# A change to a kernel

A Trainium2 kernel in raw Bass. Each change is traced through the code before it is run; then its result is given, and at the end why.

## The inputs

From the reference program:

~~~python
kernel_name = 'mk_prb_d1_jaxref_r8_12c2d6'
~~~

The reference program's inputs, by name, type and shape:

~~~text
L0_attn_hidden_states: float32 [4, 512, 512]
L0_attn_Wq: float32 [4096, 512]
L0_attn_Wk: float32 [1024, 512]
L0_attn_Wv: float32 [1024, 512]
L0_attn_Wo: float32 [512, 4096]
L0_attn_Wg: float32 [4096, 512]
L0_attn_Win: float32 [32, 512]
L0_attn_dt_bias: float32 [32]
L0_attn_A_log_bias: float32 [32]
L0_attn_gnorm_w: float32 [128]
L0_ffn_router_w: float32 [512, 16]
L0_ffn_router_b: float32 [16]
L0_ffn_router_bias: float32 [16]
L0_ffn_ew1: float32 [16, 512, 128]
L0_ffn_eb1: float32 [16, 128]
L0_ffn_ew2: float32 [16, 512, 128]
L0_ffn_eb2: float32 [16, 128]
L0_ffn_ew3: float32 [16, 128, 512]
L0_ffn_eb3: float32 [16, 512]
L0_ffn_sw1: float32 [512, 256]
L0_ffn_sb1: float32 [256]
L0_ffn_sw2: float32 [512, 256]
L0_ffn_sb2: float32 [256]
L0_ffn_sw3: float32 [256, 512]
L0_ffn_sb3: float32 [512]
~~~

## The kernel

This version passes the check below. Parts that the changes do not touch are left out, as marked.

~~~python
from contextlib import ExitStack
import numpy as np
import concourse.bass as bass
from concourse import mybir
F32 = mybir.dt.float32
F32R = mybir.dt.float32r
I32 = mybir.dt.int32
ALU = mybir.AluOpType
ACT = mybir.ActivationFunctionType
AX = mybir.AxisListType
P = 128
HID = 512
KC = HID // P
H, KV, D = 32, 8, 128
HG = H // KV
B, L = 4, 512
NCH = L // P
HALVES = 2
ROWS = B // HALVES
NT = ROWS * NCH
NTA = HALVES * NT
TOK = NT * P
E, GROUPS = 16, 4
# ... lines 24 to 27 left out
LN_EPS = 1e-5
# ... lines 29 to 35 stand in the diff
XQ = 6
CONSTS = 15
CONST_DMAS = 10
RT = E + E * E + MT
def build(nc, x, order, wq, wg, wkv, wo, wlog, dtb, alog, gnw, rb, rbias, ws1, wm, brow, b1, b2, rtab, cos, sin,
          gdram, xnd, xts, coefd, rld, bdram, slotmap, part, osd, out):
    ctx = ExitStack()
    with ctx:
        place = {}
        def sb(name, shape, dt=F32):
# ... lines 46 to 48 left out
        def as_f32(name):
            offset, shape = place[name]
            return nc.alloc_sbuf_tensor_at(name + "_f32", shape, F32, offset=offset)
        def pb(name):
            return ctx.enter_context(nc.psum_tensor(name, [P, 512], F32))
        gate = sb("gate", [P, HG, 512])
        yb = sb("yb", [P, NCH, 512])
# ... lines 56 to 61 left out
        coef = sb("coef", [P, 4, NT, H])
# ... lines 63 to 74 left out
        wgh = sb("wgh", [P, KC, 512], F32R)
        wgl = sb("wgl", [P, KC, 512], F32R)
        woh = sb("woh", [P, HG, 512], F32R)
        wol = sb("wol", [P, HG, 512], F32R)
        wkvh = sb("wkvh", [P, KC, 256], F32R)
        wkvl = sb("wkvl", [P, KC, 256], F32R)
        stage = sb("stage", [P, 2, 512])
        qh = sb("qh", [P, HG, 512], F32R)
        ql = sb("ql", [P, HG, 512], F32R)
        kh = sb("kh", [P, 512], F32R)
        kl = sb("kl", [P, 512], F32R)
        knh = sb("knh", [P, 3, P], F32R)
        knl = sb("knl", [P, 3, P], F32R)
        vh = sb("vh", [P, 512], F32R)
# ... lines 89 to 91 left out
        t2 = sb("t2", [P, 2, 512])
        y2 = sb("y2", [P, 512])
        rs = sb("rs", [P, NCH, 512])
        zh = sb("zh", [P, 512], F32R)
        zl = sb("zl", [P, 512], F32R)
        gbc = sb("gbc", [P, 2, 512])
        gm = sb("gm", [P, 2, 512])
        wfh = sb("wfh", [P, 512], F32R)
        wfl = sb("wfl", [P, 512], F32R)
        st = sb("st", [P, 512])
        sth = sb("sth", [P, 512], F32R)
        stl = sb("stl", [P, 512], F32R)
        vwh = sb("vwh", [P, 512], F32R)
        vwl = sb("vwl", [P, 512], F32R)
        cosb = sb("cosb", [P, 512])
        sinb = sb("sinb", [P, 512])
        ones = sb("ones", [P, P])
        ident = sb("ident", [P, P])
        upper = sb("upper", [P, P])
# ... lines 111 to 113 left out
        dtbb = sb("dtbb", [P, H])
        nA = sb("nA", [P, H])
        rbb = sb("rbb", [P, E])
# ... lines 117 to 120 left out
        rstd = sb("rstd", [P, NTA])
        lneps = sb("lneps", [P, 1])
        rmseps = sb("rmseps", [P, 1])
        one = sb("one", [P, 1])
        def flat(t):
# ... lines 126 to 140 stand in the diff
        shift = zhf[:, 192:192 + NTA]
# ... lines 142 to 154 stand in the diff
            return gate[:, t - NT, :] if t < NT + 4 else yb[:, t - NT - 4, :]
        def xt_group(g):
            if g < NT // 4:
                ts = slice(g * L, (g + 1) * L)
# ... lines 159 to 192 left out
        HH = [kh[:], vh[:], zh[:], wfh[:]]
        HL = [kl[:], vl[:], zl[:], wfl[:]]
        FW = [(wqfh, wqfl), (wgfh, wgfl)]
# ... lines 196 to 216 left out
        PJ = [pb("PJ0"), pb("PJ1")]
        SC, TR, YI, YE, CS, OU = [pb(n) for n in ("SC", "TR", "YI", "YE", "CS", "OU")]
        LG = [SC, YI]
        TB = [PJ[0], PJ[1], OU, YE]
# ... lines 221 to 224 left out
        DN = [[OU, YE, YI, SC], [YI, SC, YI, SC]]
        MX, MU, MH, MO = [PJ[0], PJ[1]], [TR, CS], SC, [OU, YE]
        def sem(name):
            return ctx.enter_context(nc.semaphore(name))
        per_step = dict(
            proj=10, tr=2, score=4, cstate=3, yinter=3, yintra=4, ssq=4, oproj=4,
            vraw=1, ropehi=5, vhi=1, knhi=1, dec=4, expg=3, vwhi=3, whi=4, sthi=3, tanh=4, ysq=4, ssqc=4,
            rsln=1, rms=1, zhi=4,
            coef=1, roperd=5, rope=5, q3lo=1, knlo=1, wsc=4, wlo=4, vwlo=3, stt=3, stlo=3, yt=3, y=4, gated=4, u=4, z=4, accd=4,
            ropelo=4, vlo=1, gmask=4, zlo=4,
        )
        LAGGED = {"oproj", "rsln", "rms", "zhi", "z", "accd", "zlo"}
        S = {k: sem("s_" + k) for k in per_step}
        const_in = sem("const_in")
# ... lines 239 to 248 left out
        wsplit_lo = sem("wsplit_lo")
        gb_in = [sem("gb_in0"), sem("gb_in1")]
        g_out = sem("g_out")
        dseq = sem("dve_chain")
        aseq = sem("act_chain")
# ... lines 254 to 256 left out
        xt_made = sem("xt_made")
# ... lines 258 to 264 stand in the diff
        lt_copied = sem("lt_copied")
        wl_hi = sem("wl_hi")
        wl_lo = sem("wl_lo")
        logits = sem("logits")
        to_act = sem("to_act")
        to_dve = sem("to_dve")
        g_made = sem("g_made")
        cums = sem("cums")
        gcum_made = sem("gcum_made")
        gtr = sem("gtr")
# ... lines 275 to 281 stand in the diff
        rtb_in = sem("rtb_in")
# ... lines 283 to 299 left out
        u_hi = sem("u_hi")
# ... lines 301 to 307 stand in the diff
        m3_hi = sem("m3_hi")
        m3_lo = sem("m3_lo")
# ... lines 310 to 319 left out
        m_dn = sem("m_dn")
# ... lines 321 to 347 left out
        def hold(eng, semaphore, count):
            eng.wait_ge(semaphore, count)
            eng.sem_inc(passed, 1)
        def wkvflat(t, j):
            return t[:, 2 * j:2 * j + 2, :].rearrange("p a b -> p (a b)")
# ... lines 353 to 356 left out
        def z_lo(pool, at, c, hi=zh, lo=zl):
            at.wait("zhi", c + 1)
            nc.gpsimd.tensor_tensor(lo[:], yb[:, c, :], hi[:].bitcast(F32), ALU.subtract).then_inc(S["zlo"], 1)
# ... lines 360 to 371 stand in the diff
            xv = x.rearrange("h t p n -> p (h t) n")
# ... lines 373 to 385 left out
            for t in range(NTA + 1):
                if t > NT:
                    hold(sp, xt_lo, t)
                    for k in range(2):
                        w = ((qh, ql), (woh, wol))[(t - 1 - NT) // 4][k]
                        sp.dma_start(xts[k, :, t - 1 - NT, :], plain(w[:, (t - 1) % 4, :])).then_inc(
# ... lines 392 to 417 stand in the diff
                    at = At(sp, s, half)
# ... lines 419 to 431 left out
                    def att_piece(j, src):
                        piece(half, (6 + kv * 14 + j, j % 2), src)
                    def row(w, k, j):
                        return w[bass.ds(k, 1), j].rearrange("o p n -> (o p) n")
                    if b == 0:
# ... lines 437 to 454 stand in the diff
                        att_piece(4, row(wo, kv, 0))
                        att_piece(5, row(wo, kv, 1))
# ... lines 457 to 557 left out
        def _(pool):
            g = nc.gpsimd
            made = [0]
            def link(ins):
                made[0] += 1
                ins.then_inc(const_made, 1)
                pool.wait_ge(const_made, made[0])
# ... lines 565 to 592 left out
            def step(half, kv, b, first=False):
# ... lines 594 to 597 left out
                    def gmasked(c):
                        pool.wait_ge(gb_in[c % 2], (s * 2 + c // 2 + 1) * 16)
                        if c < 2:
                            at.before("wlo", c + 3)
                        else:
                            at.wait("wlo", c - 1)
                        g.tensor_tensor(gm[:, c % 2, :].rearrange("p (h i) -> p h i", h=HG),
                                        gbc[:, c % 2, :].rearrange("p (h i) -> p h i", h=HG),
                                        amask[:].unsqueeze(1).broadcast_to([P, HG, P]),
                                        ALU.add).then_inc(S["gmask"], 1)
                    def rope_lo(i, hi, lo):
                        at.wait("ropehi", i + 1)
                        g.tensor_tensor(lo, t2[:, (5 * b + i) % 2, :], hi.bitcast(F32),
                                        ALU.subtract).then_inc(S["ropelo"], 1)
                    def v_lo():
                        at.wait("vhi", 1)
                        g.tensor_tensor(vl[:], vf[:], vh[:].bitcast(F32), ALU.subtract).then_inc(S["vlo"], 1)
                    def weight_lo(i):
                        if b == 0:
                            w_lo(i, wgh[:, i, :], wgl[:, i, :])
# ... lines 618 to 633 stand in the diff
                        weight_lo(1)
                        gmasked(0)
                        rope_lo(0, kh[:], kl[:])
# ... lines 637 to 722 left out
        def _(act):
            a = nc.scalar
            def split_hi(half, n, hi_out):
                act.wait_ge(stg[n[1]], ((piece_base(half) + n[0] - n[1]) // 2 + 1) * 16)
                a.activation(hi_out, stage[:, n[1], 0:hi_out.shape[-1]], ACT.Copy).then_inc(wsplit_hi, 1)
            for dst, src in ((cosb[:], cos), (sinb[:], sin), (dtbb[:], dtb.partition_broadcast(P)),
                             (nA[:], alog.partition_broadcast(P)), (rbb[:], rb.partition_broadcast(P)),
                             (rbiasb[:], rbias.partition_broadcast(P)), (gn[:], gnw), (b1t[:], b1), (b2t[:], b2),
# ... lines 731 to 736 stand in the diff
                    ln_std, 1)
# ... lines 738 to 747 stand in the diff
                a.activation(xt_parts(t)[0], TB[t % 4][:].rearrange("p (k n) -> p k n", k=KC),
                             ACT.Copy).then_inc(xt_hi, 1)
# ... lines 750 to 787 stand in the diff
                at.wait("rsln", 1)
                a.activation(rs[:], rs[:], ACT.Exp, scale=-0.5).then_inc(S["rms"], 1)
            def z_hi(at, c, hi=zh):
# ... lines 791 to 796 left out
            def step(half, kv, b, first=False):
# ... lines 798 to 803 left out
                        def rope_hi(i, hi):
                            at.wait("rope", i + 1)
                            a.activation(hi, t2[:, (5 * b + i) % 2, :], ACT.Copy).then_inc(S["ropehi"], 1)
                        def decay(c):
                            at.wait("gmask", c + 1)
                            for h in range(HG):
                                gv = gm[:, c % 2, h * P:(h + 1) * P]
                                ins = a.activation(gv, gv, ACT.Exp, bias=head(0, c, h))
                            ins.then_inc(S["dec"], 1)
# ... lines 813 to 824 left out
                        def weight_hi(i):
                            if b == 0:
                                w_hi(i, wgh[:, i, :])
                            else:
                                w_hi(4 + i, woh[:, i, :])
# ... lines 830 to 834 left out
                        def v_hi():
                            at.wait("tr", 1)
                            a.activation(vf[:], TR[:], ACT.Copy)
                            a.activation(vh[:], TR[:], ACT.Copy).then_inc(S["vhi"], 1)
                        def kn_hi():
                            at.wait("tr", 2)
# ... lines 841 to 885 stand in the diff
                            if not first:
# ... lines 887 to 899 left out
                        for c in range(NCH):
# ... lines 901 to 904 left out
                            if c < 3:
# ... lines 906 to 913 left out
                                a.activation(sth[:], st[:], ACT.Copy).then_inc(S["sthi"], 1)
                                if b == 1:
# ... lines 916 to 921 stand in the diff
                                if c == 1 and first and half == 0:
                                    act.wait_ge(cf_out, 32)
                                a.activation(rs[:, c - 1, :], TR[:], ACT.Copy).then_inc(S["ssqc"], 1)
# ... lines 925 to 961 left out
            a.activation(sm, sm, ACT.Exp).then_inc(rexp, 1)
            h_hi(0, 1)
# ... lines 964 to 970 stand in the diff
# ... lines 971 to 974 left out
            def w12_hi(k):
# ... lines 976 to 980 left out
# ... lines 981 to 987 stand in the diff
                a.activation(mxh[k % 2], MX[k % 2][:].rearrange("p (k n) -> p k n", k=KC), ACT.Copy).then_inc(mx_hi, 1)
            def evict(i):
                act.wait_ge(m_dn, i + 1 + 4)
# ... lines 991 to 1034 left out
        def _(pe):
            def mm3(out_, a_hi, a_lo, b_hi, b_lo, first, last):
# ... lines 1037 to 1049 stand in the diff
                pe.wait_ge(xt_lo, 4 * g + 4)
# ... lines 1051 to 1056 left out
            def turn_logits(g):
                pe.wait_ge(lt_copied, g + 1)
                for i in range(4):
                    o = (g % 2 * 4 + i) * LW
                    ins = nc.tensor.transpose(LG[g // 2][:, o:o + LW], lturned[g][:, i * P:(i + 1) * P],
                                              ident[0:LW, 0:LW])
                if g % 2:
                    ins.then_inc(logits, 1)
# ... lines 1065 to 1067 left out
            for g in range(4):
                for t in (4 * g + 4, 4 * g + 5):
# ... lines 1070 to 1089 stand in the diff
                    at.wait("zlo", c + 1)
# ... lines 1091 to 1099 left out
            def step(half, kv, b, first=False):
# ... lines 1101 to 1163 left out
                        if first and half == 0:
                            turn_logits(3)
                        at.before("gated", 4)
# ... lines 1167 to 1172 stand in the diff
                        at.before("ssqc", 4)
# ... lines 1174 to 1179 stand in the diff
                        for i in range(3):
                            ins = nc.tensor.transpose(TR[:, i * P:(i + 1) * P], t2[:, (5 * b) % 2, i * P:(i + 1) * P],
                                                      ident[:])
                        ins.then_inc(S["tr"], 1)
# ... lines 1184 to 1195 stand in the diff
                            out_proj(at, 0)
                        if b == 0:
# ... lines 1198 to 1203 stand in the diff
                        for c in range(NCH):
# ... lines 1205 to 1253 left out
            def first_ups(half):
# ... lines 1255 to 1258 left out
                pe.wait_ge(wsplit_lo, shared_base(half) + 4 + 2)
                at.before("ssqc", 4)
                at.before("stt", 3)
# ... lines 1262 to 1276 stand in the diff
            flush(0)
# ... lines 1278 to 1348 left out
        def _(dve):
# ... lines 1350 to 1352 left out
            def link(ins):
                n[0] += 1
                ins.then_inc(dseq, 1)
                dve.wait_ge(dseq, n[0])
            def bc(ap, shape, axis):
                return ap.unsqueeze(axis).broadcast_to(shape)
# ... lines 1359 to 1361 left out
            def aggregate(r):
                ts = LN_GROUPS[r]
# ... lines 1364 to 1369 stand in the diff
                    ln_rstd, 1)
            def low_parts(t):
                dve.wait_ge(xt_hi, t + 1)
# ... lines 1373 to 1384 stand in the diff
                low_parts(t)
# ... lines 1386 to 1443 stand in the diff
                v.scalar_tensor_tensor(yb[:, c, :], yb[:, c, :], gn[:, 0:1], rs[:, c, :], ALU.mult,
                                       ALU.mult).then_inc(S["z"], 1)
# ... lines 1446 to 1449 left out
            def step(half, kv, b, first=False):
# ... lines 1451 to 1491 left out
                        def head_coefs():
                            v.tensor_copy(hcoef[:, b],
                                          coef[:, :, b * NCH:(b + 1) * NCH, bass.ds(kv * HG, HG)]).then_inc(S["coef"], 1)
                            at.wait("coef", 1)
                        def v_rows():
                            at.wait("proj", 2)
                            at.before("ssq", 4)
                            v.tensor_copy(y2[:], PJ[1][:]).then_inc(S["vraw"], 1)
                        def gated(c):
                            at.wait("tanh", c + 1)
# ... lines 1502 to 1526 stand in the diff
                            rope(2, 1)
# ... lines 1528 to 1542 left out
                        for c in range(NCH):
# ... lines 1544 to 1546 left out
                            v.tensor_tensor(wfl[:], gm[:, c % 2, :], wfh[:].bitcast(F32),
                                            ALU.subtract).then_inc(S["wlo"], 1)
                            if c < 3:
                                if half == 1 and c == 0 and b == 1:
# ... lines 1551 to 1558 stand in the diff
                                at.wait("cstate", c + 1)
                                if c == 0:
                                    v.tensor_copy(st[:], CS[:]).then_inc(S["stt"], 1)
# ... lines 1562 to 1684 left out
            def route_ranks():
                link(v.tensor_tensor(prod, m12, over_picks(pos), ALU.mult))
                summed(rr, prod)
# ... lines 1688 to 1823 left out
        wg=by_group(att["Wg"], HG * D),
# ... lines 1825 to 1841 left out
    def scratch(name, shape, dt=F32):
        return nc.dram_tensor(name, shape, dt, kind="Internal").ap()
# ... lines 1844 to 1856 left out
~~~

## The check

Each version is built for the chip and then run in the instruction-level simulator with its race detector on. The run must end, and the outputs must be finite and agree with the reference within bounds. A version can fail by a data race, a semaphore race, a deadlock, NaN or inf, wrong values, a read of memory that it has not written, or a refusal by the build. The simulator fills memory that was never written with NaN and refuses most reads of bytes that still belong to an earlier tile.

## Change 1, to the kernel above

~~~diff
--- before.py
+++ after.py
@@ -29,7 +29,7 @@
 MASKED = -1e30
 LW = H + E
 STEPS = KV * ROWS
-LN_GROUPS = [slice(0, 2), slice(2, 4), slice(4, 8), slice(8, 16)]
+LN_GROUPS = [slice(0, 2), slice(2, 4), slice(4, 6), slice(6, 8), slice(8, 12), slice(12, 16)]
 HALF_PIECES = 6 + 14 * KV + 4
 SECOND_BASE = 120
 PW = 3 * 512 // 4
@@ -126,15 +126,16 @@
             return t[:].rearrange("p a b -> p (a b)")
         def plain(t):
             return t.bitcast(F32)
-        zhf, zlf, qhf, wghf, wglf, wohf, wolf, wfhf, wflf, vwhf, vwlf = [
-            as_f32(name) for name in ("zh", "zl", "qh", "wgh", "wgl", "woh", "wol", "wfh", "wfl", "vwh", "vwl")]
+        zhf, zlf, qhf, wghf, wglf, wohf, wolf, wfhf, wflf, vwhf, vwlf, khf, klf, sthf, stlf = [
+            as_f32(name) for name in ("zh", "zl", "qh", "wgh", "wgl", "woh", "wol", "wfh", "wfl", "vwh", "vwl", "kh",
+                                      "kl", "sth", "stl")]
         gflat, rflat, gmflat = flat(gate), flat(rs), flat(gm)
         wgfh, wgfl, wqfh, wqfl = flat(wgh), flat(wgl), flat(wqh), flat(wql)
-        xring = [t2[:, 0, :], t2[:, 1, :], gbc[:, 0, :], gbc[:, 1, :]]
+        xring = [t2[:, 0, :], t2[:, 1, :], gbc[:, 0, :], gbc[:, 1, :], st[:], y2[:]]
         wlh = wgfh[:, 0:KC * LW].rearrange("p (k n) -> p k n", k=KC)
         wll = wgfl[:, 0:KC * LW].rearrange("p (k n) -> p k n", k=KC)
         wlraw = rflat[:, 0:KC * LW].rearrange("p (k n) -> p k n", k=KC)
-        brraw = gmflat[0:E + 1, 0:768]
+        brraw = nc.alloc_sbuf_tensor_at("brraw", [P, 1024], F32, offset=place["vh"][0])[0:E + 1, 0:768]
         brh, brl = wgfh[0:E + 1, 1024:1792], wgfl[0:E + 1, 1024:1792]
         bst = zhf[:, 0:6 * NTA].rearrange("p (t n) -> p t n", t=NTA)
         mv = zhf[:, 128:128 + 2 * NTA].rearrange("p (t n) -> p t n", t=NTA)
@@ -142,13 +143,19 @@
         lturned = [t[0:LW, :] for t in (wfhf, wflf, vwhf, vwlf)]
         def tokens_heads(t):
             return t.rearrange("p (t n) -> p t n", t=NTA)
-        zz, ee, uu, ll = [tokens_heads(gate[:, j, :]) for j in range(4)]
-        dd, gg = [tokens_heads(yb[:, j, :]) for j in range(2)]
-        gcum = yb[:, 2, :]
+        def tokens_half(t):
+            return t.rearrange("p (t n) -> p t n", t=NT)
+        def two(t):
+            return tokens_half(t[:, 0:NT * H]), tokens_half(t[:, NT * H:2 * NT * H])
+        places = ((sthf[:], stlf[:], khf[:]), (gate[:, 0, :], gate[:, 1, :], yb[:, 0, :]))
+        zz, ee = zip(*[two(p[0]) for p in places])
+        uu, ll = zip(*[two(p[1]) for p in places])
+        dd, gg = zip(*[two(p[2]) for p in places])
+        gcum = (klf[:, 0:NT * H], yb[:, 1, 0:NT * H])
         rlog = zlf[:, 0:NTA * E].rearrange("p (t n) -> p t n", t=NTA)
-        cf = [tokens_heads(rs[:, k, :]) for k in range(4)]
         cfall = rs[:].rearrange("p k (t n) -> p k t n", t=NTA)
-        gT = gmflat[:, 0:512].rearrange("p (a b) -> p a b", a=4)
+        cf = [[tokens_half(rs[:, k, r * NT * H:(r + 1) * NT * H]) for k in range(4)] for r in range(HALVES)]
+        gT = [w.rearrange("p (a b) -> p a b", a=2) for w in (gmflat[:, 0:256], yb[:, 2, 0:256])]
         def xtile(t):
             if t < NT:
                 return acc[:, t, :]
@@ -258,7 +265,9 @@
         xt_tr = sem("xt_tr")
         xt_hi = sem("xt_hi")
         xt_lo = sem("xt_lo")
-        xn_out = [sem(f"xn_out{j}") for j in range(4)]
+        m3_in, m3_from = [sem("m3_in0"), sem("m3_in1")], 32
+        xn_out = [sem(f"xn_out{j}") for j in range(4)] + m3_in
+        xn_all = [16 * 3] * 4 + [16 * 2] * 2
         mb_in, mb_from = [sem(f"mb_in{j}") for j in range(4)], 32
         xts_out = [sem(f"xts_out{j}") for j in range(4)] + mb_in
         lt_made = sem("lt_made")
@@ -275,7 +284,7 @@
         gt_copied = sem("gt_copied")
         rl_made = sem("rl_made")
         cf_made = sem("cf_made")
-        cf_copied = sem("cf_copied")
+        wq_free = sem("wq_free")
         cf_out = sem("cf_out")
         b3_in = sem("b3_in")
         rt_in = sem("rt_in")
@@ -301,7 +310,6 @@
         u_lo = sem("u_lo")
         u_down = sem("u_down")
         u_add = sem("u_add")
-        m3_in = [sem("m3_in0"), sem("m3_in1")]
         mx_in = [sem(f"mx_in{j}") for j in range(4)]
         m12_hi = sem("m12_hi")
         m12_lo = sem("m12_lo")
@@ -360,12 +368,6 @@
         block = ctx.enter_context(nc.Block())
         @block.sync
         def _(sp):
-            for name, n in per_step.items():
-                sp.sem_inc(S[name], n)
-            sp.sem_inc(wsplit_lo, 2)
-            sp.sem_inc(m12_lo, 2)
-            sp.sem_inc(m3_lo, 2)
-            sp.sem_inc(m_dn, 4)
             def piece(half, n, src):
                 hold(sp, wsplit_lo, piece_base(half) + n[0] + 1)
                 sp.dma_start(stage[:, n[1], 0:src.shape[-1]], src).then_inc(stg[n[1]], 16)
@@ -392,26 +394,22 @@
                             xts_out[t - 1 - NT], 16)
                 if t < NTA:
                     hold(sp, xt_made, t + 1)
-                    sp.dma_start(xnd[t], xring[t % 4]).then_inc(xn_out[t % 4], 16)
-                if t in (4, 6, 8, 10):
-                    n = t // 2
+                    sp.dma_start(xnd[t], xring[t % 6]).then_inc(xn_out[t % 6], 16)
+                if t in (6, 7, 11, 12):
+                    n = {6: 2, 7: 3, 11: 4, 12: 5}[t]
                     piece(0, (n, n % 2), wq[0, n - 2])
             hold(sp, br_lo, 1)
             sp.dma_start(bdram[:, 0, :], plain(brh)).then_inc(br_out, 16)
             sp.dma_start(bdram[:, 1, :], plain(brl)).then_inc(br_out, 16)
-            def store_decays():
-                hold(sp, gt_copied, 1)
-                for a in range(HALVES):
-                    for j in range(4):
-                        sp.dma_start(gdram[a, :, j:NT:4, :], gT[j * H:(j + 1) * H, 2 * a:2 * a + 2, :]).then_inc(
-                            g_out, 16)
+            def store_decays(r):
+                hold(sp, gt_copied, r + 1)
+                for j in range(4):
+                    sp.dma_start(gdram[r, :, j:NT:4, :], gT[r][j * H:(j + 1) * H, :, :]).then_inc(g_out, 16)
+            def store_coefs():
                 hold(sp, rl_made, 1)
                 sp.dma_start(rld, rlog.rearrange("p t n -> p (t n)")).then_inc(cf_out, 16)
                 hold(sp, cf_made, 1)
                 sp.dma_start(coefd, cfall[:, :, NT:NTA, :]).then_inc(cf_out, 16)
-                hold(sp, g_out, 16 * NT)
-                for j in range(4):
-                    hold(sp, xn_out[j], 16 * 4)
             def step(half, kv, b, first=False):
                     kvn = (kv + 1) % KV
                     s = half * STEPS + kv * ROWS + b
@@ -437,18 +435,21 @@
                         att_piece(0, row(wg, kv, 0))
                         att_piece(1, row(wg, kv, 1))
                         if first and half == 0:
-                            att_piece(2, row(wg, kv, 2))
-                            att_piece(3, row(wg, kv, 3))
-                            store_decays()
+                            store_decays(0)
+                            hold(sp, g_out, 16 * 4)
+                            for done, count in zip(xn_out, xn_all):
+                                hold(sp, done, count)
                         gload(0)
                         gload(1)
                         if first and half == 1:
                             hold(sp, u_add, 8)
                             sp.dma_start(part.rearrange("t p n -> p t n"), acc[:]).then_inc(part_out, 16)
-                        if not (first and half == 0):
-                            att_piece(2, row(wg, kv, 2))
-                            att_piece(3, row(wg, kv, 3))
+                        att_piece(2, row(wg, kv, 2))
+                        att_piece(3, row(wg, kv, 3))
                         gload(2)
+                        if first and half == 0:
+                            store_coefs()
+                            store_decays(1)
                         if first and half == 1:
                             hold(sp, part_out, 16)
                             sp.dma_start(acc[:], xv[:, NT:NTA, :]).then_inc(x1_in, 16)
@@ -618,16 +619,18 @@
                         else:
                             w_lo(4 + i, woh[:, i, :], wol[:, i, :])
                     if first and half == 0:
+                        pool.wait_ge(to_act, 3)
+                        pool.wait_ge(gtr, 1)
                         rope_lo(0, kh[:], kl[:])
                         v_lo()
+                        rope_lo(1, qh[:, 0, :], ql[:, 0, :])
                         weight_lo(0)
                         weight_lo(1)
-                        rope_lo(1, qh[:, 0, :], ql[:, 0, :])
+                        rope_lo(2, qh[:, 1, :], ql[:, 1, :])
+                        gmasked(0)
+                        rope_lo(3, qh[:, 2, :], ql[:, 2, :])
                         weight_lo(2)
                         weight_lo(3)
-                        rope_lo(2, qh[:, 1, :], ql[:, 1, :])
-                        rope_lo(3, qh[:, 2, :], ql[:, 2, :])
-                        gmasked(0)
                         gmasked(1)
                     else:
                         weight_lo(0)
@@ -731,6 +734,7 @@
                              (orderb[:], order.partition_broadcast(P))):
                 act.dma_start(dst, src).then_inc(const_in, 16)
             act.wait_ge(const_made, CONSTS)
+            a.activation(klf[:, 511:512], one[:, 0:1], ACT.Sqrt)
             def deviation(r):
                 act.wait_ge(ln_stats, r + 1)
                 a.activation(rstd[:, LN_GROUPS[r]], mv[:, LN_GROUPS[r], 1], ACT.Sqrt, bias=lneps[:, 0:1]).then_inc(
@@ -738,10 +742,10 @@
             def normalise(t):
                 r = [i for i, ts in enumerate(LN_GROUPS) if ts.start <= t < ts.stop][0]
                 act.wait_ge(ln_rstd, r + 1)
-                if t >= 4:
-                    act.wait_ge(xn_out[t % 4], 16 * (t // 4))
-                    act.wait_ge(xt_tr, t - 3)
-                a.activation(xring[t % 4], xtile(t), ACT.Identity, scale=rstd[:, t:t + 1],
+                if t >= 6:
+                    act.wait_ge(xn_out[t % 6], 16 * (t // 6))
+                    act.wait_ge(xt_tr, t - 5)
+                a.activation(xring[t % 6], xtile(t), ACT.Identity, scale=rstd[:, t:t + 1],
                              bias=shift[:, t:t + 1]).then_inc(xt_made, 1)
             def high_parts(t):
                 act.wait_ge(xt_tr, t + 1)
@@ -750,38 +754,52 @@
             def copy_turned(g):
                 act.wait_ge(lt_made, g + 1)
                 a.activation(lturned[g], LTB[g % 2][0:LW, :], ACT.Copy).then_inc(lt_copied, 1)
+            def decays_exp(r):
+                act.wait_ge(to_act, 3 * r + 1)
+                a.activation(ee[r], ee[r], ACT.Exp, scale=-1.0).then_inc(to_dve, 1)
+            def decays_log(r):
+                act.wait_ge(to_act, 3 * r + 2)
+                a.activation(ll[r], uu[r], ACT.Ln).then_inc(to_dve, 1)
+            def decays_ends(r):
+                act.wait_ge(to_act, 3 * r + 3)
+                for k in (2, 3):
+                    a.activation(cf[r][k], cf[r][k], ACT.Exp).then_inc(to_dve, 1)
+            def decays_turned(r):
+                act.wait_ge(gtr, r + 1)
+                a.activation(gT[r], LG[r][:, 0:256].rearrange("p (a b) -> p a b", a=2), ACT.Copy).then_inc(
+                    gt_copied, 1)
             deviation(0)
             act.wait_ge(wl_in, 16)
             a.activation(wlh, wlraw, ACT.Copy).then_inc(wl_hi, 1)
             a.activation(onesr[:], ones[:], ACT.Copy)
             normalise(0)
             normalise(1)
-            deviation(1)
             for t in range(NTA):
-                if t == 2:
-                    deviation(2)
-                elif t == 6:
-                    deviation(3)
+                if t in (0, 1, 2, 4, 6):
+                    deviation((1, 2, 3, 3, 4, 4, 5)[t])
                 if t + 2 < NTA:
                     normalise(t + 2)
                 high_parts(t)
-                if t in (1, 2):
-                    split_hi(0, (t - 1, t - 1), wkvflat(wkvh, t - 1))
-                elif t in (4, 6, 8, 10):
-                    n = t // 2
+                if t in (3, 4):
+                    split_hi(0, (t - 3, t - 3), wkvflat(wkvh, t - 3))
+                elif t in (9, 10, 14, 15):
+                    n = {9: 2, 10: 3, 14: 4, 15: 5}[t]
                     split_hi(0, (n, n % 2), wqh[:, n - 2, :])
-                if t in (7, 11, 15):
+                if t in (5, 9, 13):
                     copy_turned(t // 4 - 1)
-                if t == 12:
+                if t == 6:
                     act.wait_ge(br_in, 16)
                     a.activation(brh, brraw, ACT.Copy).then_inc(br_hi, 1)
-                elif t == 5:
+                elif t == 7:
                     act.wait_ge(const_in, 16 * CONST_DMAS)
                     a.activation(gn[:], gn[:], ACT.Copy, scale=0.5).then_inc(aseq, 1)
                     a.activation(b1t[:], b1t[:], ACT.Copy, scale=0.5).then_inc(aseq, 1)
-            a.activation(nA[:], nA[:], ACT.Exp).then_inc(aseq, 1)
+                elif t == 12:
+                    decays_exp(0)
+                    a.activation(nA[:], nA[:], ACT.Exp).then_inc(aseq, 1)
             act.wait_ge(aseq, 3)
             copy_turned(3)
+            decays_log(0)
             def rms_batch(at, half):
                 at.before("ssqc", 4)
                 a.activation(rs[:], rs[:], ACT.Ln, scale=1.0 / D, bias=rmseps[:, 0:1]).then_inc(S["rsln"], 1)
@@ -841,45 +859,46 @@
                             a.activation(knh[:], TR[:, 0:3 * P].rearrange("p (a b) -> p a b", a=3),
                                          ACT.Copy).then_inc(S["knhi"], 1)
                         if first and half == 0:
-                            act.wait_ge(to_act, 1)
-                            a.activation(ee, ee, ACT.Exp, scale=-1.0).then_inc(to_dve, 1)
+                            act.wait_ge(cums, 1)
                             rope_hi(0, kh[:])
-                            act.wait_ge(to_act, 2)
-                            a.activation(ll, uu, ACT.Ln).then_inc(to_dve, 1)
+                            decays_ends(0)
                             v_hi()
+                            decays_turned(0)
+                            for done in xts_out:
+                                act.wait_ge(done, 32)
+                            rope_hi(1, qh[:, 0, :])
+                            decays_exp(1)
                             act.wait_ge(br_out, 48)
                             weight_hi(0)
                             weight_hi(1)
-                            for done in xts_out:
-                                act.wait_ge(done, 32)
-                            rope_hi(1, qh[:, 0, :])
-                            weight_hi(2)
                             kn_hi()
-                            weight_hi(3)
                             rope_hi(2, qh[:, 1, :])
-                            act.wait_ge(to_act, 3)
-                            a.activation(cf[2], cf[2], ACT.Exp).then_inc(to_dve, 1)
-                            a.activation(cf[3], cf[3], ACT.Exp).then_inc(to_dve, 1)
+                            decays_log(1)
                             rope_hi(3, qh[:, 2, :])
-                            act.wait_ge(gtr, 1)
-                            a.activation(gT, YE[:].rearrange("p (a b) -> p a b", a=4), ACT.Copy).then_inc(
-                                gt_copied, 1)
-                            rope_hi(4, qh[:, 3, :])
                             at.wait("coef", 1)
                             vw_hi(0)
+                            decay(0)
+                            weight_hi(2)
+                            weight_hi(3)
+                            rope_hi(4, qh[:, 3, :])
+                            decays_ends(1)
+                            decays_turned(1)
                             silu_gate(0)
-                            decay(0)
                         else:
                             if b == 0:
                                 at.before("proj", 10)
                             else:
                                 at.before("oproj", 4)
                             if half == 1 and b == 1 and type(kv) is int:
+                                rms_batch(at, half)
                                 act.wait_ge(slots_made, 1)
-                            weight_hi(0)
-                            weight_hi(1)
-                            if not first:
-                                rms_batch(at, half)
+                                weight_hi(0)
+                                weight_hi(1)
+                            else:
+                                weight_hi(0)
+                                weight_hi(1)
+                                if not first:
+                                    rms_batch(at, half)
                             rope_hi(0, kh[:])
                             v_hi()
                             rope_hi(1, qh[:, 0, :])
@@ -916,6 +935,8 @@
                                     for j in (2 * c, 2 * c + 1):
                                         w_hi(8 + j, wkvflat(wkvh, j) if j < 2 else wqh[:, j - 2, :])
                                 silu_gate(c + 1)
+                                if c == 1 and first and half == 0:
+                                    act.wait_ge(g_out, 16 * 8)
                                 exp_g(c + 1)
                             if c:
                                 at.wait("ssq", c)
@@ -964,7 +985,7 @@
             for f in (2, 3):
                 h_act(0, f)
                 h_hi(0, f)
-            act.wait_ge(u_down, NT)
+            act.wait_ge(wq_free, 1)
             for j in range(4):
                 split_hi(1, (2 + j, j % 2), wqh[:, j, :])
             attention(1)
@@ -981,7 +1002,7 @@
                 act.wait_ge(m12_lo, k + 1)
                 a.activation(w12h[k % 2], raw, ACT.Copy).then_inc(m12_hi, 1)
             def w3_hi(k):
-                act.wait_ge(m3_in[k % 2], 16 * (k // 2 + 1))
+                act.wait_ge(m3_in[k % 2], m3_from + 16 * (k // 2 + 1))
                 a.activation(w3h[k % 2], raw3[k % 2], ACT.Copy).then_inc(m3_hi, 1)
             def x_hi(k):
                 act.wait_ge(mx_tr, k + 1)
@@ -1037,13 +1058,19 @@
                 nc.tensor.matmul(out_, a_hi, b_hi, start=first, stop=False)
                 nc.tensor.matmul(out_, a_hi, b_lo, start=False, stop=False)
                 return nc.tensor.matmul(out_, a_lo, b_hi, start=False, stop=last)
+            for name, n in per_step.items():
+                pe.sem_inc(S[name], n)
+            pe.sem_inc(wsplit_lo, 2)
+            pe.sem_inc(m12_lo, 2)
+            pe.sem_inc(m3_lo, 2)
+            pe.sem_inc(m_dn, 4)
             pe.wait_ge(const_made, CONSTS)
             def turn_rows(t):
                 pe.wait_ge(xt_made, t + 1)
                 if t >= 4:
                     pe.wait_ge(xt_lo, t - 3)
                 for k in range(KC):
-                    ins = nc.tensor.transpose(TB[t % 4][:, k * P:(k + 1) * P], xring[t % 4][:, k * P:(k + 1) * P],
+                    ins = nc.tensor.transpose(TB[t % 4][:, k * P:(k + 1) * P], xring[t % 6][:, k * P:(k + 1) * P],
                                               ident[:])
                 ins.then_inc(xt_tr, 1)
             def turned_logits(g):
@@ -1070,20 +1097,20 @@
                     if t < NTA:
                         turn_rows(t)
                 turned_logits(g)
-                if g:
-                    turn_logits(g - 1)
                 for t in (4 * g + 6, 4 * g + 7):
                     if t < NTA:
                         turn_rows(t)
-            def sum_decays():
-                pe.wait_ge(g_made, 1)
-                nc.tensor.matmul(OU[:], upper[:], gg.rearrange("p t n -> p (t n)"), start=True, stop=True)
-                nc.tensor.matmul(CS[:], ones[:], gg.rearrange("p t n -> p (t n)"), start=True, stop=True).then_inc(
-                    cums, 1)
-            def turn_decays():
-                pe.wait_ge(gcum_made, 1)
-                for i in range(4):
-                    ins = nc.tensor.transpose(YE[:, i * P:(i + 1) * P], gcum[:, i * P:(i + 1) * P], ident[:])
+                if g < 3:
+                    turn_logits(g)
+            def sum_decays(r):
+                pe.wait_ge(g_made, r + 1)
+                values = gg[r].rearrange("p t n -> p (t n)")
+                nc.tensor.matmul(LG[r][:, 0:256], upper[:], values, start=True, stop=True)
+                nc.tensor.matmul(LG[r][:, 256:512], ones[:], values, start=True, stop=True).then_inc(cums, 1)
+            def turn_decays(r):
+                pe.wait_ge(gcum_made, r + 1)
+                for i in range(2):
+                    ins = nc.tensor.transpose(LG[r][:, i * P:(i + 1) * P], gcum[r][:, i * P:(i + 1) * P], ident[:])
                 ins.then_inc(gtr, 1)
             def out_proj(at, c, heads=range(HG), hi=zh, lo=zl, bank=OU):
                 if heads[0] == 0:
@@ -1167,6 +1194,8 @@
                         project(1, [wkvh[:, k, P:2 * P] for k in range(KC)], [wkvl[:, k, P:2 * P] for k in range(KC)])
                         if b == 0:
                             weights(0)
+                        if first and half == 0:
+                            sum_decays(0)
                         at.wait("roperd", 1)
                         proj_q(0)
                         at.wait("vraw", 1)
@@ -1174,6 +1203,8 @@
                         for i in range(4):
                             ins = nc.tensor.transpose(TR[:, i * P:(i + 1) * P], y2[:, i * P:(i + 1) * P], ident[:])
                         ins.then_inc(S["tr"], 1)
+                        if first and half == 0:
+                            turn_decays(0)
                         proj_q(1)
                         at.wait("rope", 1)
                         at.wait("vhi", 1)
@@ -1184,12 +1215,10 @@
                         for j in (2, 3):
                             at.wait("roperd", j)
                             proj_q(j)
-                            if j == 2 and first and half == 0:
-                                sum_decays()
                         if b == 1:
                             weights(8)
                         if first and half == 0:
-                            turn_decays()
+                            sum_decays(1)
                         if half == 1 and type(kv) is int:
                             pe.wait_ge(u_add, NT)
                         if not first:
@@ -1198,6 +1227,8 @@
                             weights(4)
                         at.wait("roperd", 4)
                         proj_g(0)
+                        if first and half == 0:
+                            turn_decays(1)
                         at.wait("ropelo", 4)
                         at.wait("q3lo", 1)
                         scores(0)
@@ -1262,15 +1293,21 @@
                 shared_up(half, 1)
             def shared_down(half, blk, tiles=range(NCH)):
                 pe.wait_ge(u_lo, u_count(half, 2 * blk + 1))
+                def product(t, j):
+                    ts = slice(t * P, (t + 1) * P)
+                    return mm3(DN[half][t][:], HH[2 * blk + j][:, ts], HL[2 * blk + j][:, ts],
+                               FW[j][0][:, 1024:1536], FW[j][1][:, 1024:1536], j == 0, False)
+                if half == 0 and blk == 1:
+                    for t in range(NCH):
+                        pe.wait_ge(u_add, t + 1)
+                        ins = product(t, 0)
+                    ins.then_inc(wq_free, 1)
                 for t in tiles:
-                    if half == 0 and blk:
-                        pe.wait_ge(u_add, t + 1)
-                    elif half == 1 and blk * NCH + t >= 2:
+                    if half == 1 and blk * NCH + t >= 2:
                         pe.wait_ge(u_add, NT + blk * NCH + t - 1)
-                    ts = slice(t * P, (t + 1) * P)
-                    for j in range(2):
-                        mm3(DN[half][t][:], HH[2 * blk + j][:, ts], HL[2 * blk + j][:, ts], FW[j][0][:, 1024:1536],
-                            FW[j][1][:, 1024:1536], j == 0, False)
+                    if half or blk == 0:
+                        product(t, 0)
+                    product(t, 1)
                     nc.tensor.matmul(DN[half][t][:], onesr[0:2, :], b3s, start=False, stop=True).then_inc(u_down, 1)
             attention(0)
             first_ups(0)
@@ -1364,6 +1401,8 @@
                 for t in range(ts.start, ts.stop):
                     ins = v.bn_aggr(mv[:, t, :], bst[:, t, :])
                 ins.then_inc(ln_stats, 1)
+            def scales(r):
+                ts = LN_GROUPS[r]
                 dve.wait_ge(ln_std, r + 1)
                 link(v.reciprocal(rstd[:, ts], rstd[:, ts]))
                 v.scalar_tensor_tensor(shift[:, ts], mv[:, ts, 0], -1.0, rstd[:, ts], ALU.mult, ALU.mult).then_inc(
@@ -1373,12 +1412,56 @@
                 hi, lo = xt_parts(t)
                 v.tensor_tensor(lo, TB[t % 4][:].rearrange("p (k n) -> p k n", k=KC), plain(hi),
                                 ALU.subtract).then_inc(xt_lo, 1)
+            shape = [P, NT, H]
+            def decays_a(r):
+                dve.wait_ge(logits, r + 1)
+                lg = LG[r][:, 0:NT * LW].rearrange("p (t n) -> p t n", t=NT)
+                link(v.tensor_tensor(zz[r], lg[:, :, 0:H], bc(dtbb[:], shape, 1), ALU.add))
+                link(v.tensor_scalar(dd[r], zz[r], -1.0, None, ALU.mult))
+                v.tensor_tensor(ee[r], zz[r], dd[r], ALU.max).then_inc(to_act, 1)
+                ins = v.tensor_tensor(rlog[:, r * NT:(r + 1) * NT, :], lg[:, :, H:LW], bc(rbb[:], [P, NT, E], 1),
+                                      ALU.add)
+                if r:
+                    ins.then_inc(rl_made, 1)
+            def decays_b(r):
+                dve.wait_ge(to_dve, 4 * r + 1)
+                link(v.tensor_scalar(uu[r], ee[r], 1.0, None, ALU.add))
+                v.tensor_scalar(dd[r], uu[r], 1.0, None, ALU.subtract).then_inc(to_act, 1)
+            def decays_c(r):
+                dve.wait_ge(to_act, 3 * r + 2)
+                link(v.tensor_scalar(gg[r], dd[r], 0.0, None, ALU.is_equal))
+                link(v.tensor_tensor(dd[r], dd[r], gg[r], ALU.add))
+                link(v.reciprocal(dd[r], dd[r]))
+                link(v.tensor_tensor(dd[r], dd[r], ee[r], ALU.mult))
+                dve.wait_ge(to_dve, 4 * r + 2)
+                link(v.tensor_tensor(ll[r], ll[r], gg[r], ALU.add))
+                link(v.tensor_tensor(ll[r], ll[r], dd[r], ALU.mult))
+                link(v.scalar_tensor_tensor(cf[r][1], zz[r], 0.0, ll[r], ALU.max, ALU.add))
+                link(v.tensor_scalar(gg[r], cf[r][1], -1.0, None, ALU.mult))
+                v.tensor_tensor(gg[r], gg[r], bc(nA[:], shape, 1), ALU.mult).then_inc(g_made, 1)
+            def decays_d(r):
+                dve.wait_ge(cums, r + 1)
+                link(v.tensor_copy(gcum[r], LG[r][:, 0:256]))
+                gc3 = tokens_half(gcum[r])
+                last3 = tokens_half(LG[r][:, 256:512])
+                v.tensor_tensor(cf[r][2], last3, gc3, ALU.subtract)
+                v.tensor_copy(cf[r][3], last3).then_inc(to_act, 1)
+                v.tensor_scalar(cf[r][0], gc3, -1.0, None, ALU.mult).then_inc(gcum_made, 1)
+            def decays_e(r):
+                dve.wait_ge(to_dve, 4 * r + 4)
+                link(v.tensor_tensor(cf[r][2], cf[r][2], cf[r][1], ALU.mult))
+                if r:
+                    dve.sem_inc(cf_made, 1)
+                else:
+                    link(v.tensor_copy(coef[:], cfall[:, :, 0:NT, :]))
             stats(0)
             link(stats(1))
             aggregate(0)
+            scales(0)
             stats(2)
             link(stats(3))
             aggregate(1)
+            scales(1)
             dve.wait_ge(wl_hi, 1)
             v.tensor_tensor(wll, wlraw, plain(wlh), ALU.subtract).then_inc(wl_lo, 1)
             for t in range(NTA):
@@ -1386,58 +1469,21 @@
                 if t < 6:
                     stats(2 * t + 4)
                     ins = stats(2 * t + 5)
-                    if t in (1, 5):
+                    if t in (0, 1, 3, 5):
                         link(ins)
-                        aggregate(t // 4 + 2)
-                elif t == 13:
+                        aggregate((2, 3, 4, 4, 5, 5)[t])
+                if t in (1, 2, 4, 6):
+                    scales((1, 2, 3, 3, 4, 4, 5)[t])
+                if t == 8:
                     dve.wait_ge(br_hi, 1)
                     v.tensor_tensor(brl, brraw, plain(brh), ALU.subtract).then_inc(br_lo, 1)
-            dve.wait_ge(const_in, 16 * CONST_DMAS)
-            shape = [P, NT, H]
-            def decays_a():
-                for r in range(HALVES):
-                    dve.wait_ge(logits, r + 1)
-                    lg = LG[r][:, 0:NT * LW].rearrange("p (t n) -> p t n", t=NT)
-                    ins = v.tensor_tensor(zz[:, r * NT:(r + 1) * NT, :], lg[:, :, 0:H], bc(dtbb[:], shape, 1), ALU.add)
-                link(ins)
-                link(v.tensor_scalar(dd, zz, -1.0, None, ALU.mult))
-                v.tensor_tensor(ee, zz, dd, ALU.max).then_inc(to_act, 1)
-            def router_logits():
-                for r in range(HALVES):
-                    lg = LG[r][:, 0:NT * LW].rearrange("p (t n) -> p t n", t=NT)
-                    ins = v.tensor_tensor(rlog[:, r * NT:(r + 1) * NT, :], lg[:, :, H:LW], bc(rbb[:], [P, NT, E], 1),
-                                          ALU.add)
-                ins.then_inc(rl_made, 1)
-            def decays_b():
-                dve.wait_ge(to_dve, 1)
-                link(v.tensor_scalar(uu, ee, 1.0, None, ALU.add))
-                v.tensor_scalar(dd, uu, 1.0, None, ALU.subtract).then_inc(to_act, 1)
-            def decays_c():
-                dve.wait_ge(to_act, 2)
-                link(v.tensor_scalar(gg, dd, 0.0, None, ALU.is_equal))
-                link(v.tensor_tensor(dd, dd, gg, ALU.add))
-                dve.wait_ge(to_dve, 2)
-                v.tensor_tensor(ll, ll, gg, ALU.add)
-                link(v.reciprocal(dd, dd))
-                link(v.tensor_tensor(ll, ll, ee, ALU.mult))
-                link(v.tensor_tensor(ll, ll, dd, ALU.mult))
-                link(v.scalar_tensor_tensor(cf[1], zz, 0.0, ll, ALU.max, ALU.add))
-                link(v.tensor_scalar(gg, cf[1], -1.0, None, ALU.mult))
-                v.tensor_tensor(gg, gg, bc(nA[:], [P, NTA, H], 1), ALU.mult).then_inc(g_made, 1)
-            def decays_d():
-                dve.wait_ge(cums, 1)
-                link(v.tensor_copy(gcum, OU[:]))
-                gc3 = tokens_heads(gcum)
-                last3 = tokens_heads(CS[:])
-                v.tensor_scalar(cf[0], gc3, -1.0, None, ALU.mult).then_inc(gcum_made, 1)
-                v.tensor_tensor(cf[2], last3, gc3, ALU.subtract)
-                v.tensor_copy(cf[3], last3).then_inc(to_act, 1)
-            def decays_e():
-                dve.wait_ge(to_dve, 4)
-                link(v.tensor_tensor(cf[2], cf[2], cf[1], ALU.mult))
-                dve.sem_inc(cf_made, 1)
-                v.tensor_copy(coef[:], cfall[:, :, 0:NT, :]).then_inc(cf_copied, 1)
-                dve.wait_ge(cf_copied, 1)
+                elif t == 10:
+                    dve.wait_ge(const_in, 16 * CONST_DMAS)
+                    decays_a(0)
+                elif t == 13:
+                    decays_b(0)
+            dve.wait_ge(aseq, 3)
+            decays_c(0)
             def late_z(at, c):
                 at.wait("rms", 1)
                 at.before("u", c + 1)
@@ -1502,25 +1548,27 @@
                             v.scalar_tensor_tensor(gate[:, c, :], gate[:, c, :], 1.0, PJ[c % 2][:], ALU.add,
                                                    ALU.mult).then_inc(S["gated"], 1)
                         if first and half == 0:
-                            dve.wait_ge(xn_out[0], 64)
-                            dve.wait_ge(xn_out[1], 64)
+                            for done, count in zip(xn_out, xn_all):
+                                dve.wait_ge(done, count)
                             rope(0, 0)
-                            decays_a()
+                            decays_d(0)
                             v_rows()
-                            decays_b()
                             rope(1, 0)
-                            decays_c()
+                            decays_e(0)
+                            head_coefs()
+                            decays_a(1)
                             rope(2, 1)
-                            decays_d()
+                            decays_b(1)
                             rope(3, 0)
-                            decays_e()
-                            head_coefs()
+                            decays_c(1)
                             rope(4, 1)
-                            router_logits()
+                            decays_d(1)
                         else:
                             head_coefs()
                             rope(0, 0)
                             v_rows()
+                            if first:
+                                route_ranks()
                             rope(1, 0)
                             if not first:
                                 late_z(at, 0)
@@ -1551,8 +1599,10 @@
                                     dve.wait_ge(x1_in, 16)
                                 if not first:
                                     late_acc(at, c, 1 - b)
-                                elif half == 1:
-                                    (route_ranks, route_bases, route_gates)[c]()
+                                elif half == 0 and c == 0:
+                                    decays_e(1)
+                                elif half == 1 and c < 2:
+                                    (route_bases, route_gates)[c]()
                                 if c < 2:
                                     vw_lo(c + 1)
                             if c < 3:
~~~

### Trace

1. Hunks, in order.
- `LN_GROUPS`: four groups become six.
- New fp32 views `khf`, `klf`, `sthf`, `stlf`; `xring` grows to six slots with `st`, `y2`; `brraw` moves from `gm` onto `vh`.
- Decay buffers split per half: half 0 in `sthf`, `stlf`, `khf`, `klf`, `gmflat`; half 1 in `gate`, `yb`.
- Semaphores: `m3_in` doubles as `xn_out[4]`, `xn_out[5]` with `m3_from = 32`; `cf_copied` goes, `wq_free` comes.
- Initial `sem_inc` seeds move from sp to pe.
- sp: ring index `t % 6`, new piece times, `store_decays(r)`, `store_coefs`.
- pool: waits on `to_act`, `gtr`; first step reordered.
- act: extra Sqrt, new prologue schedule, `decays_*`, waits on `cums`, `g_out`, `wq_free`, `m3_in`.
- pe: `turn_logits(g)` earlier, `sum_decays(r)` and `turn_decays(r)` in `LG[r]`, `shared_down` split.
- dve: `scales`, `decays_a` to `decays_e` per half, `route_ranks` earlier.

2. Ring counts. Tiles 0 to 15 give slots 0 to 3 three stores and slots 4, 5 two (t = 4, 10 and 5, 11), matching `xn_all` of 48 and 32 and `m3_from`. `normalise(6)` waits `xn_out[0] >= 16` and `xt_tr >= 1`; `normalise(15)` waits `xn_out[3] >= 32` and `xt_tr >= 10`, the store and transposes of tile 9. Both agree. Earlier users of `st` and `y2` are not printed.

3. Seeds on pe. They are pe's first instructions and pe still only adds. sp's `piece` waits `wsplit_lo`, which blocks until pe seeds it. No cycle results.

4. Layer-norm groups. act calls `deviation` 1, 2, 3, 4, 5 at t = 0, 1, 2, 4, 6. dve aggregates 2, 3, 4, 5 at t = 0, 1, 3, 5 and scales 2, 3, 4, 5 at t = 1, 2, 4, 6. Can `normalise(4)` at act t = 2 block? It needs `ln_rstd >= 3`, from `scales(2)` at dve t = 1, which needs `low_parts(1)` and `deviation(2)`, both from act t = 1. `normalise(8)` at t = 6 needs `scales(4)` at dve t = 4, and `normalise(12)` at t = 10 needs `scales(5)` at dve t = 6. Each producer comes earlier, so the chain closes.

5. Prologue cycle between act, pe and dve. `copy_turned(1)` at act t = 9 needs `turned_logits(1)`, after pe `turn_rows(9)`, which needs `normalise(9)` from act t = 7. `turn_logits(1)` follows `turn_rows(11)`, needing `xt_lo >= 8`. It raises `logits` to 1 for `decays_a(0)` at dve t = 10, which releases `decays_exp(0)` at act t = 12. `decays_b(0)` at dve t = 13 then has `to_dve >= 1`. The order is acyclic.

6. Pieces. Piece 2 is issued at sp t = 6 and held on `wsplit_lo >= 3`, that is seed 2 plus the low part of piece 0, split at act t = 3. Piece 4 at sp t = 11 needs piece 2 split at act t = 9; meanwhile `normalise(12)` to `normalise(15)` need only stores up to tile 9, already issued. Piece 5 at t = 12 needs act t = 10. The pool side lies in left-out lines.

7. Handshake counts. `to_act` rises in `decays_a`, `decays_b`, `decays_d`: 1 to 3, then 4 to 6, matching `3 * r + k`. `to_dve` rises 1, 1, 2 per half, matching `4 * r + 1`, `+ 2`, `+ 4`. `g_out` reaches 64, then 128, matching `16 * 4` and `16 * 8`. The totals agree.

8. PSUM in `LG[r]`. `sum_decays(0)` overwrites SC after `g_made >= 1`, downstream of dve's reads in `decays_a(0)`, including the `rlog` read that precedes `decays_c(0)` on dve. `turn_decays(0)` waits `gcum_made`, now on the last op of `decays_d`, after the reads of `last3`. `decays_turned(0)` waits `gtr`. Does `scores(0)` rewrite SC before act's copy? It waits `ropelo >= 4`, which follows `rope_hi(3, ...)`, later on act than `decays_turned(0)`. For YI, the first `yintra` lies in left-out lines; `decays_turned(1)` precedes the chunk loop on act.

9. `kh` and `kl`. `dd[0]`, `gg[0]` live in `khf`. act's `rope_hi(0, kh[:])` waits `cums >= 1`, the matmuls that read `gg[0]`. `gcum[0]` lives in `klf`, and pool's `rope_lo(0, ...)` waits `to_act >= 3` and `gtr >= 1`. The last dve read of `gc3` increments `gcum_made`, which precedes `gtr`. The Sqrt into `klf[:, 511:512]` precedes everything act does later, which pool waits through `ropehi`. These close.

10. Other aliases. `gmasked(0)` overwrites `gm` after `gb_in`, whose load follows `hold(sp, g_out, 16 * 4)`, so `gT[0]` is stored. `brraw` in `vh` is read at act t = 6 and dve t = 8; `v_hi` follows `tr`, downstream of dve's `v_rows`. Whether 768 columns fit `vh` plus its neighbour rests on lines 89 to 91, left out. `gated(0)` writes `gate` after `tanh`, after `decays_log(1)` on act.

11. A same-engine edge in `decays_c`. It writes `gg[r]` by `is_equal` (linked), and every later step is linked. In `decays_d`, `cf[r][2]` is unlinked, but the increment on `to_act` sits on the next dve op. `decays_e(0)` links its copy into `coef` before `head_coefs`. The Trainium skill, "VectorE: DVE Perf Modes", says an adjacent read-after-write needs a semaphore; each such pair has one.

12. Readers of `yb` for half 1. `store_decays(1)` reads `yb[:, 2, 0:256]` by DMA. `act.wait_ge(g_out, 16 * 8)` stands before `exp_g(2)` at c = 1, which plausibly gates the dve write of chunk 2; that write is left out. `turn_decays(1)` reads `yb[:, 1]` before `scores(0)` on pe. `g_out >= 64` is waited with four DMAs in flight and the next four are issued after that hold, so the count is unambiguous.

13. `rs`. `decays_e(1)` runs at dve c = 0 and releases `store_coefs`, which sp issues after `gload(2)`. `gload(2)` presumably waits `gmask` 1, which does not depend on c = 0 of dve. act overwrites `rs` only after `cf_out >= 32`. `dve.sem_inc(cf_made, 1)` follows a linked wait, which orders it.

14. `shared_down(0, 1)`. Four `product(t, 0)` open groups in `DN[0]`, four distinct banks OU, YE, YI, SC, so no start clears another group's bits (the Trainium skill, "PSUM — Partial Sum Buffer"). `wq_free` rides the last matmul reading `FW[0]`; matmuls complete in order. Whether `b3s` or `HH` alias `wqh`, and whether `tiles` splits the call into two with a repeated first block, is not printed. `shared_up` reads of `FW[0]` precede on pe.

15. `route_ranks` moves ahead of `rope(1, 0)`; its inputs and buffers are left out. `rms_batch` before `slots_made` only reorders act.

16. Weighing. No printed line gives a certain fault; counts and aliases close where visible. The riskiest new access is act's write of `kh` over `gg[0]`, closed by `act.wait_ge(cums, 1)`, with `klf` closed by `pool.wait_ge(gtr, 1)`. The remaining risk is a race in unseen lines around `yb`, `brraw` or `route_ranks`. The forecast is a pass.

Verdict before the run: it passes the check (chance of passing: 57 in 100).

### Result

The version passed the check. It also gave the right result on a Trainium2 chip.

## Why change 1 passed

A near version failed with a data race:

~~~text
PsumBankConflict: PSUM bank conflict (core 0): PE WRITE(YI) and the earlier DVE READ(YI) both use PSUM bank 4, partitions 0-31, and nothing orders them: the earlier instruction is DVE instruction #124 and engine PE is only synchronized with DVE instructions through #122.
Prior Instruction I-10286 : DVE TensorCopy out=[dt.float32@rs_set+1792:[[2048, 128], [1, 256]]] in=[dt.float32@YI_set+256:[[512, 128], [1, 256]]]  update:S[to_act]++1
[cut]
~~~

From that version to this one:

~~~diff
--- before.py
+++ after.py
@@ -1445,7 +1445,7 @@
                 gc3 = tokens_half(gcum[r])
                 last3 = tokens_half(LG[r][:, 256:512])
-                v.tensor_scalar(cf[r][0], gc3, -1.0, None, ALU.mult).then_inc(gcum_made, 1)
                 v.tensor_tensor(cf[r][2], last3, gc3, ALU.subtract)
                 v.tensor_copy(cf[r][3], last3).then_inc(to_act, 1)
+                v.tensor_scalar(cf[r][0], gc3, -1.0, None, ALU.mult).then_inc(gcum_made, 1)
             def decays_e(r):
                 dve.wait_ge(to_dve, 4 * r + 4)
~~~

The change moves the cumulative sums into `LG[r]`, one PSUM bank per half (SC, then YI). `sum_decays(r)` writes `0:256` and `256:512`; `decays_d(r)` reads both on dve; `turn_decays(r)` then transposes into `0:256` of the same bank, ordered by `pe.wait_ge(gcum_made, r + 1)`.

The rule comes from the Trainium skill, "PSUM — Partial Sum Buffer": two engines must be kept apart by bank and quadrant, even on disjoint columns.

The line that keeps it right is `v.tensor_scalar(cf[r][0], gc3, -1.0, None, ALU.mult).then_inc(gcum_made, 1)` standing last, after both reads of `last3`. The near version kept the old order, with this increment ahead of them. The message names the later read: a DVE TensorCopy from `YI_set+256` into `rs_set+1792` (3 × 512 + 256, so `cf[1][3]`) with `to_act`. PE was synchronized through #122 while the copy is #124, two dve instructions later, as that order predicts. The PE write is cut from the message; it is likely a transpose of `turn_decays(1)`.

The kernel before the change had the early increment too. There the sums sat in OU and CS and the transposes went to YE, so no bank was shared. The skill page says such a collision on the chip raises an error and can corrupt reads; the near version on a chip is not run.

The trace in hindsight. Step 8 decided it: `gcum_made` is "now on the last op of `decays_d`, after the reads of `last3`". It did not state that the hazard is per bank rather than per column, and step 16 ranked the `kh` write riskiest instead of this bank reuse.

Step 11 is false in one detail: not every later step of `decays_c` is linked, since the last multiply into `gg[r]` carries `g_made` and no `link`. The order still holds, because its reader `sum_decays(r)` waits on `g_made`.

Steps 2, 6, 8 (first `yintra`), 10 (`brraw` width), 12, 14 and 15 rested on left-out lines; steps 12 ("plausibly") and 13 ("presumably") guessed. The pass settles those doubts for the checked run: `yb`, `brraw` and `route_ranks` raised no race.

To carry over. When a change puts a TensorE write into a PSUM bank that another engine is still reading, check that the increment TensorE waits on follows the last read of any column of that bank. An order that was safe while the write went to another bank no longer is.
